# Three extra TensorE matmuls on the two state-transpose PSUM banks at the end of the Mamba prologue

A Trainium2 kernel in raw Bass, reviewed for correctness before it was run.

## The reference

~~~python
import numpy as np
import jax
import jax.numpy as jnp
def _softmax(x, axis=-1):
    return jax.nn.softmax(x, axis=axis)
def _gelu(x):
    return jax.nn.gelu(x, approximate=True)
def _silu(x):
    return jax.nn.silu(x)
def _sigmoid(x):
    return jax.nn.sigmoid(x)
def _layernorm(x, axis=-1, eps=1e-05):
    m = jnp.mean(x, axis=axis, keepdims=True)
    v = jnp.var(x, axis=axis, keepdims=True)
    return (x - m) / jnp.sqrt(v + eps)
def _scatter_add(tgt, idx, src, axis=0):
    return tgt.at[idx].add(src)
def _segment_sum(src, seg, n):
    return jax.ops.segment_sum(src, seg, n)
kernel_name = 'mk_adaln_d1_jaxref_r4_d3448b'
def setup_inputs(seed: int=0):
    np.random.seed(seed)
    _w = jnp.asarray
    def _L0_attn_setup():
        import jax, jax.numpy as jnp
        import numpy as np
        D_MODEL = 256
        D_INNER = 512
        D_STATE = 16
        D_CONV = 4
        DT_RANK = 64
        BATCH = 2
        SEQ = 256
        LN_EPS = 1e-05
        def _mk_layer(key):
            k = jax.random.split(key, 5)
            return {'in_proj': jax.random.normal(k[0], (2 * D_INNER, D_MODEL)) * 0.02, 'conv_w': jax.random.normal(k[1], (D_INNER, 1, D_CONV)) * 0.2, 'conv_b': jnp.zeros((D_INNER,)), 'x_proj': jax.random.normal(k[2], (DT_RANK + 2 * D_STATE, D_INNER)) * 0.02, 'dt_w': jax.random.normal(k[3], (D_INNER, DT_RANK)) * 0.02, 'dt_b': jnp.full((D_INNER,), -4.6), 'A_log': jnp.log(jnp.tile(jnp.arange(1.0, D_STATE + 1.0), (D_INNER, 1))), 'D': jnp.ones((D_INNER,)), 'out_proj': jax.random.normal(k[4], (D_MODEL, D_INNER)) * 0.02}
        def _mamba(x, in_proj, conv_w, conv_b, x_proj, dt_w, dt_b, A_log, Dp, out_proj):
            Bb, L, _ = x.shape
            xz = jnp.einsum('bld,ed->ble', x, in_proj)
            xi, z = jnp.split(xz, 2, axis=-1)
            xc = jnp.transpose(xi, (0, 2, 1))
            xc = jax.lax.conv_general_dilated(xc, conv_w, (1,), [(D_CONV - 1, 0)], dimension_numbers=('NCH', 'OIH', 'NCH'), feature_group_count=D_INNER)
            xc = xc + conv_b[None, :, None]
            xi = jax.nn.silu(jnp.transpose(xc, (0, 2, 1)))
            dbc = jnp.einsum('bld,ed->ble', xi, x_proj)
            dt, Bm, Cm = jnp.split(dbc, [DT_RANK, DT_RANK + D_STATE], axis=-1)
            dt = jax.nn.softplus(jnp.einsum('blr,dr->bld', dt, dt_w) + dt_b)
            A = -jnp.exp(A_log)
            dA = jnp.exp(dt[..., None] * A)
            dBx = (dt * xi)[..., None] * Bm[:, :, None, :]
            def step(h, inp):
                a, bx, c = inp
                h = a * h + bx
                return (h, jnp.einsum('bds,bs->bd', h, c))
            h0 = jnp.zeros((Bb, D_INNER, D_STATE), x.dtype)
            _, ys = jax.lax.scan(step, h0, (jnp.moveaxis(dA, 1, 0), jnp.moveaxis(dBx, 1, 0), jnp.moveaxis(Cm, 1, 0)))
            y = jnp.moveaxis(ys, 0, 1) + xi * Dp
            y = y * jax.nn.silu(z)
            return jnp.einsum('ble,de->bld', y, out_proj)
        key = jax.random.key(seed)
        kx, kf, kb = jax.random.split(key, 3)
        inp = {'x': jax.random.normal(kx, (BATCH, SEQ, D_MODEL), jnp.float32)}
        for pref, kk in (('f_', kf), ('b_', kb)):
            for name, v in _mk_layer(kk).items():
                inp[pref + name] = v
        inp['ln_g'] = jnp.ones((D_MODEL,))
        inp['ln_b'] = jnp.zeros((D_MODEL,))
        return inp
    _L0_attn_in = _L0_attn_setup()
    def _L0_ffn_setup():
        import jax, jax.numpy as jnp
        import numpy as np
        D_IN, D_HID = (256, 1024)
        def _ternary(key, shape):
            return jax.random.randint(key, shape, -1, 2).astype(jnp.float32)
        def _tlin(x, w, s):
            return jnp.einsum('bsi,oi->bso', x, w) * s
        key = jax.random.key(seed)
        ks = jax.random.split(key, 12)
        inv = lambda fan: 1.0 / np.sqrt(fan).astype(np.float32)
        return {'x': jax.random.normal(ks[0], (4, 512, D_IN), dtype=jnp.float32), 'w1_w': _ternary(ks[1], (D_HID, D_IN)), 'w1_s': jax.random.uniform(ks[2], (D_HID,), dtype=jnp.float32) * inv(D_IN), 'w2_w': _ternary(ks[3], (D_HID, D_IN)), 'w2_s': jax.random.uniform(ks[4], (D_HID,), dtype=jnp.float32) * inv(D_IN), 'h1_w': _ternary(ks[5], (D_HID, D_HID)), 'h1_s': jax.random.uniform(ks[6], (D_HID,), dtype=jnp.float32) * inv(D_HID), 'h2_w': _ternary(ks[7], (D_HID, D_HID)), 'h2_s': jax.random.uniform(ks[8], (D_HID,), dtype=jnp.float32) * inv(D_HID), 'w3_w': _ternary(ks[9], (D_IN, D_HID)), 'w3_s': jax.random.uniform(ks[10], (D_IN,), dtype=jnp.float32) * inv(D_HID)}
    _L0_ffn_in = _L0_ffn_setup()
    _L0_c = _w((lambda *s: np.random.randn(*s).astype(np.float32) * 0.05)(2, 256))
    _L0_wmod = _w((lambda *s: np.random.randn(*s).astype(np.float32) * 0.05)(256, 6 * 256) * 256 ** (-0.5))
    _d = {'L0_attn_x': _L0_attn_in['x'], 'L0_attn_f_in_proj': _L0_attn_in['f_in_proj'], 'L0_attn_f_conv_w': _L0_attn_in['f_conv_w'], 'L0_attn_f_conv_b': _L0_attn_in['f_conv_b'], 'L0_attn_f_x_proj': _L0_attn_in['f_x_proj'], 'L0_attn_f_dt_w': _L0_attn_in['f_dt_w'], 'L0_attn_f_dt_b': _L0_attn_in['f_dt_b'], 'L0_attn_f_A_log': _L0_attn_in['f_A_log'], 'L0_attn_f_D': _L0_attn_in['f_D'], 'L0_attn_f_out_proj': _L0_attn_in['f_out_proj'], 'L0_attn_b_in_proj': _L0_attn_in['b_in_proj'], 'L0_attn_b_conv_w': _L0_attn_in['b_conv_w'], 'L0_attn_b_conv_b': _L0_attn_in['b_conv_b'], 'L0_attn_b_x_proj': _L0_attn_in['b_x_proj'], 'L0_attn_b_dt_w': _L0_attn_in['b_dt_w'], 'L0_attn_b_dt_b': _L0_attn_in['b_dt_b'], 'L0_attn_b_A_log': _L0_attn_in['b_A_log'], 'L0_attn_b_D': _L0_attn_in['b_D'], 'L0_attn_b_out_proj': _L0_attn_in['b_out_proj'], 'L0_attn_ln_g': _L0_attn_in['ln_g'], 'L0_attn_ln_b': _L0_attn_in['ln_b'], 'L0_ffn_w1_w': _L0_ffn_in['w1_w'], 'L0_ffn_w1_s': _L0_ffn_in['w1_s'], 'L0_ffn_w2_w': _L0_ffn_in['w2_w'], 'L0_ffn_w2_s': _L0_ffn_in['w2_s'], 'L0_ffn_h1_w': _L0_ffn_in['h1_w'], 'L0_ffn_h1_s': _L0_ffn_in['h1_s'], 'L0_ffn_h2_w': _L0_ffn_in['h2_w'], 'L0_ffn_h2_s': _L0_ffn_in['h2_s'], 'L0_ffn_w3_w': _L0_ffn_in['w3_w'], 'L0_ffn_w3_s': _L0_ffn_in['w3_s'], 'L0_c': _L0_c, 'L0_wmod': _L0_wmod}
    _x0 = _d['L0_attn_x']
    _d['L0_attn_x'] = jax.random.normal(jax.random.fold_in(jax.random.key(seed), 1), (2, 4096, 256), dtype=_x0.dtype)
    del _x0
    return _d
def reference(L0_attn_x, L0_attn_f_in_proj, L0_attn_f_conv_w, L0_attn_f_conv_b, L0_attn_f_x_proj, L0_attn_f_dt_w, L0_attn_f_dt_b, L0_attn_f_A_log, L0_attn_f_D, L0_attn_f_out_proj, L0_attn_b_in_proj, L0_attn_b_conv_w, L0_attn_b_conv_b, L0_attn_b_x_proj, L0_attn_b_dt_w, L0_attn_b_dt_b, L0_attn_b_A_log, L0_attn_b_D, L0_attn_b_out_proj, L0_attn_ln_g, L0_attn_ln_b, L0_ffn_w1_w, L0_ffn_w1_s, L0_ffn_w2_w, L0_ffn_w2_s, L0_ffn_h1_w, L0_ffn_h1_s, L0_ffn_h2_w, L0_ffn_h2_s, L0_ffn_w3_w, L0_ffn_w3_s, L0_c, L0_wmod):
    def _L0_attn_ref(x, f_in_proj, f_conv_w, f_conv_b, f_x_proj, f_dt_w, f_dt_b, f_A_log, f_D, f_out_proj, b_in_proj, b_conv_w, b_conv_b, b_x_proj, b_dt_w, b_dt_b, b_A_log, b_D, b_out_proj, ln_g, ln_b):
        import jax, jax.numpy as jnp
        import numpy as np
        D_MODEL = 256
        D_INNER = 512
        D_STATE = 16
        D_CONV = 4
        DT_RANK = 64
        BATCH = 2
        SEQ = 256
        LN_EPS = 1e-05
        def _mk_layer(key):
            k = jax.random.split(key, 5)
            return {'in_proj': jax.random.normal(k[0], (2 * D_INNER, D_MODEL)) * 0.02, 'conv_w': jax.random.normal(k[1], (D_INNER, 1, D_CONV)) * 0.2, 'conv_b': jnp.zeros((D_INNER,)), 'x_proj': jax.random.normal(k[2], (DT_RANK + 2 * D_STATE, D_INNER)) * 0.02, 'dt_w': jax.random.normal(k[3], (D_INNER, DT_RANK)) * 0.02, 'dt_b': jnp.full((D_INNER,), -4.6), 'A_log': jnp.log(jnp.tile(jnp.arange(1.0, D_STATE + 1.0), (D_INNER, 1))), 'D': jnp.ones((D_INNER,)), 'out_proj': jax.random.normal(k[4], (D_MODEL, D_INNER)) * 0.02}
        def _mamba(x, in_proj, conv_w, conv_b, x_proj, dt_w, dt_b, A_log, Dp, out_proj):
            Bb, L, _ = x.shape
            xz = jnp.einsum('bld,ed->ble', x, in_proj)
            xi, z = jnp.split(xz, 2, axis=-1)
            xc = jnp.transpose(xi, (0, 2, 1))
            xc = jax.lax.conv_general_dilated(xc, conv_w, (1,), [(D_CONV - 1, 0)], dimension_numbers=('NCH', 'OIH', 'NCH'), feature_group_count=D_INNER)
            xc = xc + conv_b[None, :, None]
            xi = jax.nn.silu(jnp.transpose(xc, (0, 2, 1)))
            dbc = jnp.einsum('bld,ed->ble', xi, x_proj)
            dt, Bm, Cm = jnp.split(dbc, [DT_RANK, DT_RANK + D_STATE], axis=-1)
            dt = jax.nn.softplus(jnp.einsum('blr,dr->bld', dt, dt_w) + dt_b)
            A = -jnp.exp(A_log)
            dA = jnp.exp(dt[..., None] * A)
            dBx = (dt * xi)[..., None] * Bm[:, :, None, :]
            def step(h, inp):
                a, bx, c = inp
                h = a * h + bx
                return (h, jnp.einsum('bds,bs->bd', h, c))
            h0 = jnp.zeros((Bb, D_INNER, D_STATE), x.dtype)
            _, ys = jax.lax.scan(step, h0, (jnp.moveaxis(dA, 1, 0), jnp.moveaxis(dBx, 1, 0), jnp.moveaxis(Cm, 1, 0)))
            y = jnp.moveaxis(ys, 0, 1) + xi * Dp
            y = y * jax.nn.silu(z)
            return jnp.einsum('ble,de->bld', y, out_proj)
        xb = x[:, ::-1, :]
        yf = jax.nn.sigmoid(_mamba(x, f_in_proj, f_conv_w, f_conv_b, f_x_proj, f_dt_w, f_dt_b, f_A_log, f_D, f_out_proj))
        yb = jax.nn.sigmoid(_mamba(xb, b_in_proj, b_conv_w, b_conv_b, b_x_proj, b_dt_w, b_dt_b, b_A_log, b_D, b_out_proj))
        d = 0.5 * (yf + yb[:, ::-1, :])
        mu = jnp.mean(d, axis=-1, keepdims=True)
        var = jnp.var(d, axis=-1, keepdims=True)
        d = (d - mu) * jax.lax.rsqrt(var + LN_EPS) * ln_g + ln_b
        return d + x
    def _L0_ffn_ref(x, w1_w, w1_s, w2_w, w2_s, h1_w, h1_s, h2_w, h2_s, w3_w, w3_s):
        import jax, jax.numpy as jnp
        import numpy as np
        D_IN, D_HID = (256, 1024)
        def _ternary(key, shape):
            return jax.random.randint(key, shape, -1, 2).astype(jnp.float32)
        def _tlin(x, w, s):
            return jnp.einsum('bsi,oi->bso', x, w) * s
        h = jax.nn.silu(_tlin(x, w1_w, w1_s)) * _tlin(x, w2_w, w2_s)
        h = jax.nn.gelu(_tlin(h, h1_w, h1_s), approximate=False)
        h = jax.nn.gelu(_tlin(h, h2_w, h2_s), approximate=False)
        return _tlin(h, w3_w, w3_s)
    x = L0_attn_x
    mod = (_silu(L0_c) @ L0_wmod).reshape(L0_c.shape[0], 6, 1, -1)
    sa, ca, ga, sb, cb, gb = (mod[:, 0], mod[:, 1], mod[:, 2], mod[:, 3], mod[:, 4], mod[:, 5])
    ga = (2 * (ga >= 0) - 1) * jnp.maximum(jnp.abs(ga), 0.25)
    gb = (2 * (gb >= 0) - 1) * jnp.maximum(jnp.abs(gb), 0.25)
    h = _layernorm(x, axis=-1) * (1 + ca) + sa
    x = x + ga * _L0_attn_ref(h, L0_attn_f_in_proj, L0_attn_f_conv_w, L0_attn_f_conv_b, L0_attn_f_x_proj, L0_attn_f_dt_w, L0_attn_f_dt_b, L0_attn_f_A_log, L0_attn_f_D, L0_attn_f_out_proj, L0_attn_b_in_proj, L0_attn_b_conv_w, L0_attn_b_conv_b, L0_attn_b_x_proj, L0_attn_b_dt_w, L0_attn_b_dt_b, L0_attn_b_A_log, L0_attn_b_D, L0_attn_b_out_proj, L0_attn_ln_g, L0_attn_ln_b)
    h = _layernorm(x, axis=-1) * (1 + cb) + sb
    x = x + gb * _L0_ffn_ref(h, L0_ffn_w1_w, L0_ffn_w1_s, L0_ffn_w2_w, L0_ffn_w2_s, L0_ffn_h1_w, L0_ffn_h1_s, L0_ffn_h2_w, L0_ffn_h2_s, L0_ffn_w3_w, L0_ffn_w3_s)
    return x
_drawn_inputs = setup_inputs
def setup_inputs(seed=0):
    import zlib
    import numpy as np
    out = dict(_drawn_inputs(seed))
    spreads = {'L0_attn_f_conv_b': (0.0, 0.1),
     'L0_attn_f_dt_b': (-4.599999904632568, 0.2),
     'L0_attn_f_D': (1.0, 0.2),
     'L0_attn_b_conv_b': (0.0, 0.1),
     'L0_attn_b_dt_b': (-4.599999904632568, 0.2),
     'L0_attn_b_D': (1.0, 0.2),
     'L0_attn_ln_g': (1.0, 0.2),
     'L0_attn_ln_b': (0.0, 0.1)}
    factors = {}
    for name, (base, spread) in spreads.items():
        noise = np.random.default_rng([zlib.crc32(name.encode()), seed]).standard_normal(out[name].shape)
        drawn = base * np.exp(spread * noise) if base else spread * noise
        out[name] = jnp.asarray(drawn.astype(out[name].dtype))
    for name, factor in factors.items():
        out[name] = (out[name] * factor).astype(out[name].dtype)
    return out
~~~

## The kernel before

This version passed the check below.

Parts that the change does not touch are left out, as marked.

~~~python
from contextlib import ExitStack
import concourse.bass as bass
from concourse import mybir
F32 = mybir.dt.float32
F32R = mybir.dt.float32r
I32 = mybir.dt.int32
ALU = mybir.AluOpType
ACT = mybir.ActivationFunctionType
P = 128
BATCH, SEQ, DM = 2, 4096, 256
DI, DS, DCONV, DTR, DH = 512, 16, 4, 64, 1024
LNK = 10
T = 512
NC = SEQ // T
NCH = BATCH * NC
NPASS = 2
NALL = NPASS * NCH
TS = T // P
KM = DM // P
KI = DI // P
KH = DH // P
HALO = DCONV - 1
B0 = DTR
STEPS = DS * KI
EPS = 1e-5
COL_CW, COL_CB, COL_DTB, COL_D, COL_A = 0, 16, 20, 24, 28
NCOL = COL_A + KI * DS
J_LN, J_X, J_Y, J_CONV = (0, 1), (2, 3, 5, 6), (4, 7, 8, 10), (9, 11, 12, 13)
AT_LN, AT_X, AT_Y, AT_CONV = (0, 1), (5, 7, 10, 15), (9, 14, 15, 18), (17, 21, 25, 29)
J_OUT, J_B, J_C, J_DT, J_Z = (14, 21), 15, 16, (17, 18, 19, 20), (22, 23, 24, 25)
AT_OUT, AT_B, AT_C, AT_DT, AT_Z = (33, 49), 38, 41, (46, 47, 48, 50), (55, 57, 59, 61)
NFB = 3
BANK = (0, 1, 2, 0, 1, 2, 0, 1, 2, 0, 1, 1, 2, 0, 1, 2, 0, 1, 2, 0, 1, 2, 0, 1, 2, 0)
TAIL = [*J_Y, *J_OUT]
FRONT = [i for i in range(len(BANK)) if i not in TAIL]
NDA = 3
SLOT = [k % NDA for k in range(STEPS - 1)] + [1]
ACT_LAG, DVE_LAG = 3, 2
NORM_S = (2, 3)
RSTD_S = 5
AT_XN = 28
BASE_S = (8, 9, 10)
GATE_S = 6
JOIN_Y, JOIN_STAT, JOIN_AGGR, JOIN_VAR, JOIN_RSTD, JOIN_GAIN, JOIN_BASE = 1, 3, 4, 5, 7, 10, 11
AT_LND = 38
ADD_S = (14, 15)
AT_SILU = (28, 32, 36, 40)
AT_EXP = (54, 57)
AT_LNP = (55, 58)
BP = 4
CBK = 10
SINIT = 2
FFN_WEIGHTS = ("w1T", "w2T", "h1T", "h2T", "w3T")
PIECE, RING = 2 * DH, 4
RAW_ROWS = 128
# ... lines 56 to 85 left out
def adaln_mamba_ffn(nc, a, out, yb_dram, x1_dram, xn_dram, b_dram, w_raw):
# ... lines 87 to 91 left out
    with ExitStack() as ctx:
        def sem(name):
            return ctx.enter_context(nc.semaphore(name))
        def sbuf(c, name, shape, dt=F32):
            return c.enter_context(nc.sbuf_tensor(name, shape, dt))
        bank = [ctx.enter_context(nc.psum_tensor(f"bank{i}", [P, T], F32)) for i in range(8)]
        ident = sbuf(ctx, "ident", [P, P])
        cols = sbuf(ctx, "cols", [P, 2, NCOL])
        mod = sbuf(ctx, "mod", [P, 12, BATCH])
# ... lines 101 to 104 left out
        s_raw = sem("w_raw")
        setup(nc, sbuf, a, bank, ident, cols, mod, gain, norm_c, fcol, any_odd)
        S = {n: sem(n) for n in SEM_NAMES}
        mamba(nc, a, bank, ident, cols, mod, gain, norm_c, x_v, yb_v, x1_v, xn_v, b_dram, w_raw, s_raw, S)
        ffn(nc, sem, sbuf, bank, ident, mod, gain, norm_c, fcol, any_odd, w_raw, s_raw, x1_v, out_v)
SEM_NAMES = [
    "w_in", "w_out", "init", "go", "x_in", "ln", "fill0", "fill1", "fill2", "drain0", "drain1", "drain2", "halo", "xi", "z",
# ... lines 112 to 114 left out
def setup(nc, sbuf, a, bank, ident, cols, mod, gain, norm_c, fcol, any_odd):
    with ExitStack() as c:
# ... lines 117 to 136 left out
        p_in = [c.enter_context(nc.semaphore(f"s_p_in{i}")) for i in range(RING)]
        s_round, s_diff, s_odd = (c.enter_context(nc.semaphore(n)) for n in ("s_round", "s_diff", "s_odd"))
        s_in, s_pool, s_silu, s_v, s_pe, s_a = (c.enter_context(nc.semaphore(n)) for n in
# ... lines 140 to 154 left out
        def _(pool):
            pool.memset(ident[:, :], 0.0).then_inc(s_pool, 1)
            pool.memset(norm_c[:, 0, :], EPS)
            pool.memset(norm_c[:, 1, :], -0.5)
            pool.memset(norm_c[:, 2, :], -1.0)
            pool.memset(ones[:, :], 1.0).then_inc(s_pool, 1)
            pool.wait_ge(s_pool, 2)
            pool.affine_select(out=ident[:, :], in_=ident[:, :], compare_op=ALU.not_equal, fill=1.0, base=0,
                               pattern=[[-1, P]], channel_multiplier=1).then_inc(s_pool, 1)
            for n in range(len(pieces)):
# ... lines 165 to 185 left out
        def _(pe):
# ... lines 187 to 199 left out
            pe.wait_ge(s_odd, len(pieces))
            pe.matmul(bank[7][0:1, 0:len(pieces)], ones[:, 0:1], odd[:, :], start=True, stop=True).then_inc(s_pe, 1)
        @block.vector
        def _(dve):
# ... lines 204 to 246 left out
def mamba(nc, a, bank, ident, cols, mod, gain, norm_c, x_v, yb_v, x1_v, xn_v, b_dram, w_raw, s_raw, S):
    FB, DA, HT = bank[0:NFB], bank[NFB:NFB + NDA], bank[NFB + NDA:]
    fill, drain = [S[f"fill{i}"] for i in range(NFB)], [S[f"drain{i}"] for i in range(NFB)]
    b_in = (S["b_in0"], S["b_in1"])
    PASS = ("b_", "f_")
    with ExitStack() as c:
        def sb(name, shape):
            return c.enter_context(nc.sbuf_tensor(f"m_{name}", shape, F32))
# ... lines 255 to 271 left out
        u = sb("u", [P, BATCH, KI, T])
        dbB = sb("dbB", [P, T])
        Ct = sb("Ct", [P, BATCH, TS, DS])
        Bs = sb("Bs", [P, 2, BP, T])
# ... lines 276 to 324 left out
        def front_weights(w):
            return ((w_in[:, :, :], a[w + "in_projT"].rearrange("(k p) n -> p k n", p=P)),
                    (w_x[:, :, :], a[w + "x_projT"].rearrange("(k p) n -> p k n", p=P)),
                    (w_dt[:, :], a[w + "dt_wT"]))
        @block.sync
        def _(sp):
            def load_front(ps):
                for dst, src in front_weights(PASS[ps]):
                    sp.dma_start(dst, src).then_inc(S["w_in"], 16)
            def load_out(ps):
                sp.dma_start(w_out[:, :, :], a[PASS[ps] + "out_projT"].rearrange("(k p) n -> p k n", p=P)
                             ).then_inc(S["w_out"], 16)
            def load_x(ch):
                if rev(ch):
                    wait(sp, S["ln"], ch.at(LNK, 0))
                    sp.dma_start(xy[:, :, :], x_v[ch.batch, ch.time(True)]).then_inc(S["x_in"], 16)
                    return
                wait_filled(sp, ch.go(-1), J_LN[1])
                if ch.opens():
                    sp.sem_inc(S["go"], 1)
                    sp.wait_ge(S["xn_out"], 16 * NCH)
                sp.sem_inc(S["go"], 1)
                sp.dma_start(xn[:, :, :], xn_v[ch.batch, ch.time(False)]).then_inc(S["xn_in"], 16)
            def store_xn(ch):
                sp.wait_ge(S["ln"], ch.at(LNK, 7))
                sp.dma_start(xn_v[ch.batch, ch.time(True)], xn[:, :, :]).then_inc(S["xn_out"], 16)
            def store_base(ch):
                sp.wait_ge(S["ln"], ch.at(LNK, LNK))
                sp.dma_start(x1_v[ch.batch, ch.time(True)], base[:, :, :]).then_inc(S["base_out"], 16)
            def store_b(ch):
                wait_drained(sp, ch, J_B)
                sp.dma_start(b_dram[ch.batch], dbB[B0:B0 + DS, :]).then_inc(S["b_st"], 16)
            def load_b(ch, j):
                wait(sp, S["dbx"], ch.at(2 * DS, 2 * BP * (j - 1)))
                if j == 0:
                    sp.sem_inc(S["go"], 1)
                    sp.wait_ge(S["b_st"], ch.at(16, 16))
                sp.dma_start(Bs[:, j % 2, :, :], b_dram[ch.batch, BP * j:BP * (j + 1), :].partition_broadcast(P)
                             ).then_inc(b_in[j % 2], 16)
            def load_join(ch):
                if ch.opens():
                    sp.wait_ge(S["y_out"], 16 * NCH)
                    sp.sem_inc(S["go"], 1)
                    sp.wait_ge(S["base_out"], 16 * NCH)
                    sp.sem_inc(S["go"], 1)
                wait(sp, S["comb"], ch.local(CBK, 0))
                sp.dma_start(xy[:, :, :], yb_v[ch.batch, ch.time(False)]).then_inc(S["yb_in"], 16)
                sp.dma_start(base[:, :, :], x1_v[ch.batch, ch.time(False)]).then_inc(S["base_in"], 16)
            def store_x1(ch):
                sp.wait_ge(S["comb"], ch.local(CBK, CBK))
                sp.dma_start(x1_v[ch.batch, ch.time(False)], ysb[:, ch.batch, :, :]).then_inc(S["y_out"], 16)
            def store_y(ch):
                wait_drained(sp, ch, J_OUT[1])
                sp.dma_start(yb_v[ch.batch, ch.time(True)], ysb[:, ch.batch, :, :]).then_inc(S["y_out"], 16)
            def prologue(ch):
                load_front(0)
                load_out(0)
                for k in range(2):
                    load_x(ch.go(k))
                    store_xn(ch.go(k))
                    store_base(ch.go(k))
                store_b(ch)
                load_b(ch, 0)
                load_b(ch, 1)
            def body(ch):
                if ch.last():
                    wait_filled(sp, ch, J_Z[-1])
                    load_front(1)
                if ch.ps == 1 and ch.number() == NCH + 1:
                    wait_filled(sp, ch.go(-2), J_OUT[1])
                    load_out(1)
                if has(ch, 2):
                    load_x(ch.go(2))
                load_b(ch, 2)
                load_b(ch, 3)
                if joins(ch, -2):
                    store_x1(ch.go(-2))
                if joins(ch, -1):
                    load_join(ch.go(-1))
                if norms(ch, 2):
                    store_xn(ch.go(2))
                    store_base(ch.go(2))
                if has(ch, 1):
                    store_b(ch.go(1))
                    load_b(ch.go(1), 0)
                if has(ch, -1) and rev(ch.go(-1)):
                    store_y(ch.go(-1))
                if has(ch, 1):
                    load_b(ch.go(1), 1)
            def flush(ch):
                store_x1(ch.go(-1))
                load_join(ch)
                store_x1(ch)
                sp.wait_ge(S["y_out"], ch.at(16, 16))
            schedule(sp, body, flush, prologue)
        @block.tensor
        def _(pe):
            def turn(i, src, m, ch):
                wait_free(pe, ch, i)
                for s in range(TS):
                    mm = pe.transpose(FB[BANK[i]][:, s * P:(s + 1) * P], src(s), ident[:, :])
                mm.then_inc(fill[BANK[i]], 1)
            def part(ch, i, k, kn, lhsT, rhs, rows=P):
                if k == 0:
                    wait_free(pe, ch, i)
                mm = pe.matmul(FB[BANK[i]][0:rows, :], lhsT, rhs, start=(k == 0), stop=(k == kn - 1))
                if k == kn - 1:
                    mm.then_inc(fill[BANK[i]], 1)
            def front(ch, g):
                q = ch.batch
                for k in range(KM):
                    if g == AT_LN[k]:
                        if k == 0:
                            if rev(ch):
                                pe.wait_ge(S["ln"], ch.at(LNK, 7))
                            else:
                                pe.wait_ge(S["xn_in"], ch.local(16, 16))
                        turn(J_LN[k], lambda s: xn[:, s, k * P:(k + 1) * P], k, ch)
                for m in range(KI):
                    k = g - AT_X[m]
                    if 0 <= k < KM:
                        if m == 0:
                            if ch.opens() and ch.batch == 0 and k == 0:
                                pe.wait_ge(S["w_in"], 48 * (ch.ps + 1))
                            wait_drained(pe, ch, J_LN[k])
                        part(ch, J_X[m], k, KM, w_in[:, k, m * P:(m + 1) * P], hT[:, k, :])
                    k = g - AT_CONV[m]
                    if 0 <= k < DCONV:
                        if k == 0:
                            if m == 0:
                                if ch.opens() and ch.batch == 0:
                                    pe.wait_ge(S["init"], SINIT + ch.ps)
                                pe.wait_ge(S["halo"], ch.at(2, 1))
                            if BANK[J_X[m]] != BANK[J_CONV[m]]:
                                wait_drained(pe, ch, J_X[m])
                        o = HALO - k if rev(ch) else k
                        part(ch, J_CONV[m], k, DCONV, diag[:, m * DCONV + k, :], xpre[:, m, o:o + T])
                    if g == AT_DT[m]:
                        if m == 0:
                            wait_drained(pe, ch, J_B)
                        part(ch, J_DT[m], 0, 1, w_dt[:, m * P:(m + 1) * P], dbB[0:DTR, :])
                    k = g - AT_Z[m]
                    if 0 <= k < KM:
                        part(ch, J_Z[m], k, KM, w_in[:, k, (KI + m) * P:(KI + m + 1) * P], hT[:, k, :])
                    if g == AT_B + m:
                        pe.wait_ge(S["xi"], ch.at(KI, m + 1))
                        part(ch, J_B, m, KI, w_x[:, m, 0:B0 + DS], xi[:, q, m, :], B0 + DS)
                for half in range(2):
                    if g == AT_C + half:
                        if half == 0:
                            wait_free(pe, ch, J_C)
                        for s in (2 * half, 2 * half + 1):
                            for k in range(KI):
                                mm = pe.matmul(FB[BANK[J_C]][:, s * DS:(s + 1) * DS], xi[:, q, k, s * P:(s + 1) * P],
                                               w_x[:, k, B0 + DS:], start=(k == 0), stop=(k == KI - 1))
                        if half == 1:
                            mm.then_inc(fill[BANK[J_C]], 1)
            def tail(ch, g):
                q = ch.batch
                for m in range(KI):
                    if g == AT_Y[m]:
                        if m == 0:
                            pe.wait_ge(S["stt"], ch.at(STEPS, STEPS))
                        turn(J_Y[m], lambda s: acc[:, q, s, m * P:(m + 1) * P], m, ch)
                for i in range(2):
                    r = g - AT_OUT[i]
                    if 0 <= r < 4:
                        if r == 0:
                            if i == 0:
                                if ch.opens() and ch.batch == 0:
                                    pe.wait_ge(S["w_out"], 16 * (ch.ps + 1))
                                pe.wait_ge(S["gate"], ch.at(2, 2))
                            wait_free(pe, ch, J_OUT[i])
                        s = 2 * i + r // 2
                        for k in (0, 1) if r % 2 == 0 else (2, 3):
                            mm = pe.matmul(FB[BANK[J_OUT[i]]][:, (r // 2) * DM:(r // 2 + 1) * DM], z[:, q, k, s * P:(s + 1) * P],
                                           w_out[:, k, :], start=(k == 0), stop=(k == KI - 1))
                        if r == 3:
                            mm.then_inc(fill[BANK[J_OUT[i]]], 1)
            def turn_h(ch, s, t):
                if t == 0:
                    pe.wait_ge(S["scan"], ch.at(STEPS, KI * (s + 1)))
                wait(pe, S["stt"], ch.at(STEPS, TS * s + t - 1))
                for m in range(KI):
                    mm = pe.transpose(HT[t % 2][:, m * P:(m + 1) * P], h[:, s % 2, m, t * P:(t + 1) * P], ident[:, :])
                mm.then_inc(S["ht_fill"], 1)
            def body(ch):
                for s in range(DS):
                    for t in range(TS):
                        if s:
                            turn_h(ch, s - 1, t)
                        elif has(ch, -1):
                            turn_h(ch.go(-1), DS - 1, t)
                        if has(ch, -1):
                            tail(ch.go(-1), TS * s + t)
                        if has(ch, 1):
                            front(ch.go(1), TS * s + t)
            def prologue(ch):
                for g in range(STEPS):
                    front(ch, g)
            def flush(ch):
                for t in range(TS):
                    turn_h(ch, DS - 1, t)
                for g in range(STEPS):
                    tail(ch, g)
            schedule(pe, body, flush, prologue)
        @block.scalar
        def _(act):
            def front(ch, g):
                q = ch.batch
                cv = cols[:, ch.ps, :]
                g -= ACT_LAG
                for k in range(KM):
                    if g == AT_LN[k]:
                        wait_filled(act, ch, J_LN[k])
                        act.activation(hT[:, k, :], FB[BANK[J_LN[k]]][:, :], ACT.Identity, bias=mod[:, k, q:q + 1],
                                       scale=mod[:, 2 + k, q:q + 1]).then_inc(drain[BANK[J_LN[k]]], 1)
                lo = 0 if rev(ch) else HALO
                for m in range(KI):
                    if g == AT_X[m] + KM - 1:
                        if m == 0:
                            wait(act, S["halo"], ch.at(2, -2))
                            act.wait_ge(S["init"], SINIT)
                            act.copy(xpre[:, :, T:] if rev(ch) else xpre[:, :, 0:HALO],
                                     no_halo[:, :, :] if ch.opens() else halo[:, q, :, :]).then_inc(S["halo"], 1)
                        wait_filled(act, ch, J_X[m])
                        act.copy(xpre[:, m, lo:lo + T], FB[BANK[J_X[m]]][:, :]).then_inc(drain[BANK[J_X[m]]], 1)
                        if m == KI - 1:
                            for i in (KI - 2, KI - 1):
                                wait_drained(act, ch, J_X[i])
                            act.wait_ge(S["halo"], ch.at(2, 1))
                            act.copy(halo[:, q, :, :], xpre[:, :, 0:HALO] if rev(ch) else xpre[:, :, T:]
                                     ).then_inc(S["halo"], 1)
                    if g == AT_CONV[m] + DCONV - 1:
                        wait_filled(act, ch, J_CONV[m])
                        b = BANK[J_CONV[m]]
                        act.activation(u[:, q, m, :], FB[b][:, :], ACT.Identity,
                                       bias=cv[:, COL_CB + m:COL_CB + m + 1]).then_inc(drain[b], 1)
                    if g == AT_Z[m] + KM - 1:
                        wait_filled(act, ch, J_Z[m])
                        b = BANK[J_Z[m]]
                        act.copy(z[:, q, m, :], FB[b][:, :]).then_inc(drain[b], 1)
                if g == AT_B + KI - 1:
                    wait(act, S["b_st"], ch.at(16, 0))
                    wait_filled(act, ch, J_B)
                    act.copy(dbB[0:B0 + DS, :], FB[BANK[J_B]][0:B0 + DS, :]).then_inc(drain[BANK[J_B]], 1)
                if g == AT_C + 1:
                    wait(act, S["stt"], ch.at(STEPS, -STEPS))
                    wait_filled(act, ch, J_C)
                    act.copy(Ct[:, q, :, :], FB[BANK[J_C]][:, 0:TS * DS].rearrange("p (t s) -> p t s", s=DS)
                             ).then_inc(drain[BANK[J_C]], 1)
                for m in range(KI):
                    if g == AT_DT[m]:
                        wait_filled(act, ch, J_DT[m])
                        bias = cv[:, COL_DTB + m:COL_DTB + m + 1]
                        b = BANK[J_DT[m]]
                        act.activation(u[:, q, m, :], FB[b][:, :], ACT.Abs, bias=bias)
                        act.activation(dt[:, q, m, :], FB[b][:, :], ACT.Relu, bias=bias).then_inc(drain[b], 1)
                for half in range(2):
                    m = 2 * half
                    o = u[:, q, m:m + 2, :]
                    if g + ACT_LAG == AT_EXP[half]:
                        for i in (m, m + 1):
                            wait_drained(act, ch, J_DT[i])
                        act.activation(o, o, ACT.Exp, scale=-1.0).then_inc(S["sp_exp"], 1)
                    if g + ACT_LAG == AT_LNP[half]:
                        act.wait_ge(S["sp_exp"], ch.at(2, half + 1))
                        act.activation(o, o, ACT.Ln, bias=1.0).then_inc(S["sp_ln"], 1)
            def silu(ch, g):
                for m in range(KI):
                    if g == AT_SILU[m]:
                        if has(ch, 1):
                            xi_silu(ch.go(1), m)
                        wait_drained(act, ch, J_Z[m])
                        o = z[:, ch.batch, m, :]
                        act.activation(o, o, ACT.Silu).then_inc(S["z"], 1)
            def xi_silu(ch, m):
                if m == 0:
                    wait(act, S["gate"], ch.at(2, -2))
                wait_drained(act, ch, J_CONV[m])
                act.activation(xi[:, ch.batch, m, :], u[:, ch.batch, m, :], ACT.Silu).then_inc(S["xi"], 1)
            def tail(ch, g):
                for i in range(2):
                    if g == AT_OUT[i] + 3 + ACT_LAG:
                        if i == 0:
                            wait(act, S["y_out"], ch.at(16, -16))
                        wait_filled(act, ch, J_OUT[i])
                        b = BANK[J_OUT[i]]
                        act.activation(ysb[:, ch.batch, 2 * i:2 * i + 2, :], FB[b][:, :].rearrange("p (s n) -> p s n", s=2),
                                       ACT.Tanh, scale=0.5).then_inc(drain[b], 1)
            def norm_x(ch):
                wait(act, S["xn_out"], ch.at(16, 0))
                if not ch.first():
                    act.sem_inc(S["go"], 1)
                    wait_filled(act, ch.go(-1), J_LN[1])
                    act.sem_inc(S["go"], 1)
                act.wait_ge(S["ln"], ch.at(LNK, 6))
                for s in range(TS):
                    ins = act.activation(xn[:, s, :], xy[:, s, :], ACT.Identity, scale=mv[:, s, 3:4], bias=mv[:, s, 5:6])
                ins.then_inc(S["ln"], 1)
            def norm_y(ch):
                act.wait_ge(S["comb"], ch.local(CBK, 7))
                for s in range(TS):
                    y = ysb[:, ch.batch, s, :]
                    ins = act.activation(y, y, ACT.Identity, scale=mv[:, s, 3:4], bias=mv[:, s, 5:6])
                ins.then_inc(S["comb"], 1)
            def decay(ch, k):
                s, m = divmod(k, KI)
                if k == 0:
                    act.wait_ge(S["dt_done"], ch.at(2, 2))
                wait(act, S["scan"], ch.at(STEPS, k - since_slot(k) + 1))
                col = COL_A + m * DS + s
                act.activation(DA[SLOT[k]][:, :], dt[:, ch.batch, m, :], ACT.Exp, scale=cols[:, ch.ps, col:col + 1]
                               ).then_inc(S["da"], 1)
            copies = [(w_raw[name][r:r + RAW_ROWS], a[name][r:r + RAW_ROWS]) for name in w_raw
                      for r in range(0, a[name].shape[0], RAW_ROWS)]
            def body(ch):
                for k in range(STEPS):
                    decay(ch, k)
                    if ch.first() and k % 2 == 0 and k // 2 < len(copies):
                        act.dma_start(*copies[k // 2]).then_inc(s_raw, 16)
                    front(ch, STEPS + k)
                    if has(ch, -1):
                        tail(ch.go(-1), k)
                    if has(ch, 1):
                        front(ch.go(1), k)
                    silu(ch, k)
                    if k == AT_XN and norms(ch, 2):
                        norm_x(ch.go(2))
                    if k == AT_LND and joins(ch, -2):
                        norm_y(ch.go(-2))
            def prologue(ch):
                for k in range(2):
                    norm_x(ch.go(k))
                for g in range(STEPS):
                    front(ch, g)
                    for m in range(KI):
                        if g == AT_SILU[m]:
                            xi_silu(ch, m)
            def flush(ch):
                norm_y(ch.go(-1))
                for g in range(STEPS):
                    tail(ch, g)
                norm_y(ch)
            schedule(act, body, flush, prologue)
        @block.gpsimd
        def _(pool):
            def rstd(sem, count):
                pool.wait_ge(sem, count(0))
                pool.tensor_tensor(mv[:, :, 3], mv[:, :, 2], norm_c[:, 1, :], ALU.pow).then_inc(sem, 1)
                pool.wait_ge(sem, count(1))
                pool.tensor_tensor(mv[:, :, 4], mv[:, :, 0], mv[:, :, 3], ALU.mult).then_inc(sem, 1)
                pool.wait_ge(sem, count(2))
                pool.tensor_tensor(mv[:, :, 5], mv[:, :, 4], norm_c[:, 2, :], ALU.mult).then_inc(sem, 1)
            def norm(ch):
                pool.wait_ge(S["ln"], ch.at(LNK, 2))
                pool.tensor_tensor(mv[:, :, 2], mv[:, :, 1], norm_c[:, 0, :], ALU.add).then_inc(S["ln"], 1)
                rstd(S["ln"], lambda k: ch.at(LNK, 3 + k))
            def gains(i, q):
                return gain[:, i, q, :].unsqueeze(1).broadcast_to((P, TS, DM))
            def make_base(ch, i):
                pool.wait_ge(S["ln"], ch.at(LNK, 7 + i))
                if i == 0:
                    wait(pool, S["base_out"], ch.at(16, 0))
                    pool.tensor_tensor(base[:, :, :], xn[:, :, :], gains(1, ch.batch), ALU.mult).then_inc(S["ln"], 1)
                if i == 1:
                    pool.tensor_tensor(base[:, :, :], base[:, :, :], xy[:, :, :], ALU.add).then_inc(S["ln"], 1)
                if i == 2:
                    pool.tensor_tensor(base[:, :, :], base[:, :, :], gains(2, ch.batch), ALU.add).then_inc(S["ln"], 1)
            def add_dt(ch, half):
                q = ch.batch
                m = slice(2 * half, 2 * half + 2)
                for i in (2 * half, 2 * half + 1):
                    wait_drained(pool, ch, J_DT[i])
                    pool.sem_inc(S["go"], 1)
                pool.wait_ge(S["sp_ln"], ch.at(2, half + 1))
                pool.tensor_tensor(dt[:, q, m, :], dt[:, q, m, :], u[:, q, m, :], ALU.add).then_inc(S["dt_done"], 1)
            def make_u(ch, half):
                q = ch.batch
                m = slice(2 * half, 2 * half + 2)
                pool.wait_ge(S["dt_done"], ch.at(2, half + 1))
                pool.tensor_tensor(u[:, q, m, :], dt[:, q, m, :], xi[:, q, m, :], ALU.mult).then_inc(S["u_ready"], 1)
            def gate(ch, half):
                q = ch.batch
                m = slice(2 * half, 2 * half + 2)
                if half == 0:
                    pool.wait_ge(S["z"], ch.at(KI, KI))
                    for i in (KI - 2, KI - 1):
                        wait_drained(pool, ch, J_Y[i])
                pool.tensor_tensor(z[:, q, m, :], z[:, q, m, :], xi[:, q, m, :], ALU.mult).then_inc(S["gate"], 1)
            def keep_state(ch, s):
                pool.wait_ge(S["scan"], ch.at(STEPS, KI * (s + 1)))
                pool.sem_inc(S["go"], 1)
                pool.tensor_copy(state[:, ch.batch, s, :], h[:, s % 2, :, 0 if rev(ch) else T - 1]).then_inc(S["save"], 1)
            def weigh_b(ch, s, half):
                m = slice(2 * half, 2 * half + 2)
                wait(pool, S["scan"], ch.at(STEPS, KI * (s - 2) + 2 * half + 2))
                pool.tensor_tensor(dBx[:, s % 2, m, :], u[:, ch.batch, m, :],
                                   Bs[:, (s // BP) % 2, s % BP, :].unsqueeze(1).broadcast_to((P, 2, T)),
                                   ALU.mult).then_inc(S["dbx"], 1)
            def join(ch, s):
# ... lines 726 to 744 left out
            def make_diag(k):
# ... lines 746 to 748 left out
                for i in (2 * k, 2 * k + 1):
                    ins = pool.tensor_scalar(diag[:, i, :], ident[:, :], cols[:, 1, COL_CW + i:COL_CW + i + 1], None, ALU.mult)
                if i == KI * DCONV - 1:
                    ins.then_inc(S["init"], 1)
# ... lines 753 to 802 left out
        def _(dve):
# ... lines 804 to 854 left out
            def weigh(ch, s, t):
# ... lines 856 to 858 left out
                if s == 0:
                    if t == 0:
                        wait_drained(dve, ch, J_C)
                    dve.tensor_scalar(acc[:, q, t, :], HT[t % 2][:, :], scale, None, ALU.mult).then_inc(S["stt"], 1)
                else:
                    dve.wait_ge(S["stt"], ch.at(STEPS, TS * (s - 1) + t + 1))
                    dve.scalar_tensor_tensor(out=acc[:, q, t, :], in0=HT[t % 2][:, :], scalar=scale,
                                             in1=acc[:, q, t, :], op0=ALU.mult, op1=ALU.add).then_inc(S["stt"], 1)
            def body(ch):
# ... lines 868 to 879 left out
            def prologue(ch):
                for k in range(KI * DCONV):
                    ins = dve.tensor_scalar(diag[:, k, :], ident[:, :], cols[:, 0, COL_CW + k:COL_CW + k + 1], None, ALU.mult)
                ins.then_inc(S["init"], 1)
                dve.memset(no_halo[:, :, :], 0.0).then_inc(S["init"], 1)
# ... lines 885 to 897 left out
def ffn(nc, sem, sbuf, bank, ident, mod, gain, norm_c, fcol, any_odd, w_raw, s_raw, x1_v, out_v):
    F_12, F_H1, F_LN, F_H2, F_3 = 0, 2 * KH, 3 * KH, 3 * KH + KM, 4 * KH + KM
    FJOBS = F_3 + 2
    X_12, X_H1, X_LN, X_H2 = 0, KH, 2 * KH, 2 * KH + KM
    XTILES = 3 * KH + KM
    NBK = 6
    XR = 2
    FLN = 5
    with ExitStack() as c:
# ... lines 907 to 923 left out
        S = {n: c.enter_context(nc.semaphore("f_" + n)) for n in
# ... lines 925 to 960 left out
        def _(sp):
            def load(ch):
                if ch.number() is None or ch.number() >= BATCH:
                    sp.wait_ge(S["fin"], ch.go(-BATCH).at(2, 2))
                sp.dma_start(x1[:, ch.batch, :, :], x1_v[ch.batch, ch.time(False)]).then_inc(S[f"x_in{ch.batch}"], 16)
            def body(ch):
                if not ch.last():
                    load(ch.go(1))
                sp.wait_ge(S["fin"], ch.at(2, 2))
                sp.sem_inc(S["go"], 1)
                sp.dma_start(out_v[ch.batch, ch.time(False)], ot[:, :, :]).then_inc(S["o_out"], 16)
            load(Chunk(0, 0, 0))
            sp.wait_ge(s_raw, 16 * sum(w.shape[0] // RAW_ROWS for w in w_raw.values()))
# ... lines 974 to 979 left out
        def _(pe):
            def program(one_pass):
# ... lines 982 to 994 left out
                def turn(ch):
                    pe.wait_ge(S["ln"], ch.at(FLN, 5))
                    for k in range(KM):
                        b = job(ch, F_LN + k)[0]
                        wait_free(pe, ch, F_LN + k)
                        for s in range(TS):
                            mm = pe.transpose(bank[b][:, s * P:(s + 1) * P], xn[:, s, k * P:(k + 1) * P], ident[:, :])
                        mm.then_inc(fill[b], 1)
                def wait_weights(ch, i):
# ... lines 1004 to 1035 left out
            with pe.If_ne(odd.val, 0):
                program(False)
            with pe.Else():
                program(True)
        @block.scalar
        def _(act):
# ... lines 1042 to 1085 left out
        def _(dve):
# ... lines 1087 to 1113 left out
            def body(ch):
# ... lines 1115 to 1135 left out
                for i in range(2):
# ... lines 1137 to 1140 left out
                    dve.tensor_tensor(o, bank[b][:, :].rearrange("p (s n) -> p s n", s=2),
                                      gain[:, 3, q, :].unsqueeze(1).broadcast_to((P, 2, DM)), ALU.mult).then_inc(drain[b], 1)
                    wait_drained(dve, ch, F_3 + i)
                    dve.tensor_tensor(o, o, x1[:, q, 2 * i:2 * i + 2, :], ALU.add).then_inc(S["fin"], 1)
# ... lines 1145 to 1147 left out
def kernel(**inputs):
# ... lines 1149 to 1167 left out
    arrays["ffn_cols"] = np.stack([by_partition(g[f"L0_ffn_{n}_s"]) for n in ("w1", "w2", "h1", "h2")], axis=1)
    nc = bacc.Bacc("TRN2", target_bir_lowering=False, num_devices=1)
    feeds, aps = {}, {}
    for name, v in arrays.items():
        v = np.ascontiguousarray(v)
        feeds[f"in_{name}"] = v
        aps[name] = nc.dram_tensor(f"in_{name}", v.shape, mybir.dt.from_np(v.dtype), kind="ExternalInput").ap()
    shape = (BATCH, SEQ, DM)
    out = nc.dram_tensor("out", shape, F32, kind="ExternalOutput").ap()
    yb = nc.dram_tensor("yb_dram", shape, F32, kind="Internal").ap()
    x1 = nc.dram_tensor("x1_dram", shape, F32, kind="Internal").ap()
    xn = nc.dram_tensor("xn_dram", shape, F32, kind="Internal").ap()
    b = nc.dram_tensor("b_dram", (BATCH, DS, T), F32, kind="Internal").ap()
    w_raw = {n: nc.dram_tensor(f"raw_{n}", aps[n].shape, F32, kind="Internal").ap()
# ... lines 1182 to 1186 left out
~~~

## The change

After the first chunk's front work has been issued, the PE prologue gains three matmuls into the otherwise idle `HT` banks. Two are transpose-mode products of the identity that form one accumulation group in `HT[0]`. The third uses a stride-0 column of `ident` as the stationary operand, to spread row 70 of `dbB` over all 128 partitions of `HT[1]`. Nothing reads the results: the lines exercise accumulating transposes and a PE broadcast of a B row, and the main pipeline is meant to compute what it did before.

~~~diff
--- before.py
+++ after.py
@@ -521,8 +521,11 @@
                             front(ch.go(1), TS * s + t)
             def prologue(ch):
                 for g in range(STEPS):
                     front(ch, g)
+                pe.matmul(HT[0][:, 0:128], ident[:, :], ident[:, :], start=True, stop=False, is_transpose=True)
+                pe.matmul(HT[0][:, 0:128], ident[:, :], ident[:, :], start=False, stop=True, is_transpose=True)
+                pe.matmul(HT[1][:, :], ident[0:80, 70:71].broadcast_to((80, 128)), dbB[0:80, :], start=True, stop=True)
             def flush(ch):
                 for t in range(TS):
                     turn_h(ch, DS - 1, t)
                 for g in range(STEPS):
~~~

## The check

The check is the build for the chip, then a run in the instruction-level simulator with its race detector on. The run must end, and the outputs must be finite and agree with the reference within bounds. The ways it can end:

A. it passes
B. a data race: two accesses to the same memory (SBUF, PSUM or DRAM) that nothing orders, a PSUM bank conflict among them
C. a semaphore race: a wait that different increments can meet, or an increment or clear that is not ordered with a wait and can change what the wait sees
D. deadlock or hang: instructions wait on each other for ever, whether the build finds the cycle, the simulator stops, or the run times out
E. NaN or inf turns up in an output or on the way
F. wrong values: finite, but they differ from the reference by more than the check allows
G. a read of memory that was never written or still holds another tile's data, or an access out of bounds
H. the build refuses the kernel: no space, an operand or instruction that the hardware rules do not allow, or a check of the builder such as low-precision accumulation
I. the chip stops the program with an error

## The review, before the run

**Banks.** `HT = bank[NFB + NDA:]` is banks 6 and 7. In the code shown, mamba uses 0–2 for `FB`, 3–5 for `DA`, and 6–7 only through `turn_h` (PE writes) and `weigh` (DVE reads). The new lines run after `for g in range(STEPS): front(ch, g)` and before the first `turn_h`, which comes at s=1 of the first body.

DVE should first touch bank 6 after one `ht_fill` and bank 7 after two. Both increments follow the new matmuls on the in-order PE. No other engine should be in these banks at that time.

Setup also writes bank 7 for its odd count. By the end of the prologue, PE has waited on `S["ln"]` and many drains of the mamba block, so that use is well past.

**Write after write on PE.** `turn_h` later overwrites 128×512 of each bank with no wait on the new writes. Both writers are PE, whose matmuls complete in order. The accumulation groups in `part` already write one region repeatedly with no semaphore between.

**Written bits.** The Trainium skill's PSUM page says `first_mm` clears the bits of the whole bank over the written quadrants and leaves the data. The first new line clears bank 6 and sets columns 0–127; the second adds there. Nobody reads the sum. `turn_h` uses `pe.transpose` as before and covers all 512 columns in four blocks, so no stale value survives.

**`dbB[0:80, :]`.** ACT writes exactly these rows: `act.copy(dbB[0:B0 + DS, :], ...)`, with B0 + DS = 80. PE has executed `wait_drained(pe, ch, J_B)` at g = AT_DT[0] = 46 of the same prologue, so the read is initialised and ordered.

The next write to `dbB` needs `wait_filled(act, ch, J_B)` for the next chunk. That fill follows the new matmul in PE order, so the write after read is closed. The store to `b_dram` only reads `dbB`.

**`ident`.** It is finished in setup and only read in the mamba code shown.

**Semaphores.** The new lines carry no `then_inc` and no wait. `fill`, `drain`, `ht_fill`, `stt` and `scan` keep their counts on every trip, so neither a new cycle nor an ambiguous wait can arise.

**Shapes and dtypes.**
- Transposes: 128×128 fp32 in, 128×128 fp32 out, so output and input dtypes match.
- Broadcast: K=80, M=128, N=512 fp32, which fills one 2 KiB bank exactly. The operands start at partition 0.
- `ident[0:80, 70:71].broadcast_to((80, 128))` has partition step one row and free step 0. Row 70 lies inside 0–79, so the output is `dbB[70, :]` on every partition.

**Numerics.** Finite `dbB` values are multiplied by 0 or 1, so no NaN appears. No output depends on the results.

**Least trusted place.** The pair with `is_transpose=True` and `start=False` is the risk. The rest of the code shown goes through `pe.transpose` and never accumulates a transpose. The builder could refuse the keyword or the accumulation, or the simulator could lack it.

The PSUM page says that 1- and 2-byte transposes never accumulate, but an fp32 transpose set its own bits in test. It gives no rule forbidding `start=False` on fp32. The low-precision accumulation check should not apply to fp32.

The stride-0 stationary operand is the second question. The TensorE page's fast-weight-load condition admits column steps from -1,023 to 1,024 and excludes fp32, so step 0 has no stated ban. Both are acceptance questions; no ordering or value fault was found.

Chances: A 0.72, B 0.03, C 0.01, D 0.01, E 0.01, F 0.02, G 0.02, H 0.16, I 0.02.

Forecast: A.

## The result

The version passed the check.

## An earlier try

An earlier version of this change read memory that it had not written, or went out of bounds:

~~~text
RuntimeError: Attempt to read data for sbuf tensor m_dbB (id: 46) accessed memory that's partially uninitialized
~~~

From that version to this one:

~~~diff
--- before.py
+++ after.py
@@ -518,19 +518,19 @@
                         if has(ch, -1):
                             tail(ch.go(-1), TS * s + t)
                         if has(ch, 1):
                             front(ch.go(1), TS * s + t)
             def prologue(ch):
                 for g in range(STEPS):
                     front(ch, g)
                 pe.matmul(HT[0][:, 0:128], ident[:, :], ident[:, :], start=True, stop=False, is_transpose=True)
                 pe.matmul(HT[0][:, 0:128], ident[:, :], ident[:, :], start=False, stop=True, is_transpose=True)
-                pe.matmul(HT[1][:, :], ident[0:96, 80:81].broadcast_to((96, 128)), dbB[0:96, :], start=True, stop=True)
+                pe.matmul(HT[1][:, :], ident[0:80, 70:71].broadcast_to((80, 128)), dbB[0:80, :], start=True, stop=True)
             def flush(ch):
                 for t in range(TS):
                     turn_h(ch, DS - 1, t)
                 for g in range(STEPS):
                     tail(ch, g)
             schedule(pe, body, flush, prologue)
         @block.scalar
         def _(act):
             def front(ch, g):
~~~

## Why

**`dbB` rows, the riskiest place.** The only write to `dbB` in the code shown is `act.copy(dbB[0:B0 + DS, :], FB[BANK[J_B]][0:B0 + DS, :])`, and B0 + DS = 64 + 16 = 80. The tile has 128 partitions, so no line shown writes rows 80 to 127. The new line reads `dbB[0:80, :]`, which is exactly the written set.

The earlier try decides this point. It read `dbB[0:96, :]`, which stays inside the tile but takes in 16 unwritten rows. The simulator stopped it with `accessed memory that's partially uninitialized`. Only that line differs between the two versions.

A zero in the stationary operand does not excuse such a read, because all 96 rows enter the contraction. The one-hot column also had to move. Column 80 of `ident` has its 1 in row 80, outside the written rows. Column 70 has it in row 70, inside 0 to 79.

**Order of that read.** `if g == AT_DT[m]` with m = 0 runs `wait_drained(pe, ch, J_B)` at g = 46 of the prologue. The `J_B` drain is signalled by the one `act.copy` that writes all 80 rows, so the wait covers rows 64 to 79 too, although the dt matmul itself reads only `dbB[0:DTR, :]`. The new matmul follows on the same in-order engine.

The next overwrite of `dbB` follows `wait_filled(act, ch, J_B)` for the next chunk. PE signals that fill only in the body, after the new matmul. Placing the new line ahead of the `front` loop would remove the first ordering (not run).

**Banks 6 and 7.** `HT = bank[NFB + NDA:]` shares nothing with `FB` (0–2) or `DA` (3–5). The first `turn_h` comes in the first body, after the prologue on PE. Its four transposes rewrite all 512 columns of a bank before `mm.then_inc(S["ht_fill"], 1)`, so the extra products are overwritten before that signal. The wait on the DVE side of `weigh` is among the lines left out; the pass under the race detector supports it.

**Semaphores.** The new lines have no `then_inc`, so every count stays as before. If the wait left out of `weigh` counts `ht_fill`, an increment of `ht_fill` here would let `weigh` run one `turn_h` early (not run).

**Builder and operands.** The passing run shows that the build and simulator accept three things: `is_transpose=True` with `start=False` in fp32, a stationary operand with free step 0, and K = 80. The third matmul writes 128 × 512 fp32, exactly one bank.

**Not settled.** No line shown reads the extra products. The check therefore does not show whether the second transpose added to the first or replaced it, nor that `HT[1]` held row 70 on every partition. It shows only that the instructions are accepted and leave the output within bounds.

## On a chip

The Trainium skill's PSUM page reports that an fp32 transpose set the written bits in its tests, but it gives no measurement of an fp32 transpose accumulating with `start=False`; nothing shown measures a stationary operand with free step 0 either. Since the code overwrites both banks before their first signalled use, wrong values there should not reach the output, but no chip run is shown.

## The review in hindsight

The forecast was right. The deciding step was the comparison of `dbB[0:80, :]` with the only writer, `act.copy(dbB[0:B0 + DS, :], ...)`, with B0 + DS worked out as 80, together with the `J_B` wait at g = 46. The earlier try failed on exactly this quantity, so it was the right one to compute rather than to assume from the tile's 128 partitions.

Naming the accumulating transpose as the least trusted place was reasonable, because no other line shown uses that form. The pass closes the question of acceptance by the build and the simulator.

One argument was weak. The column-step range was taken from the fast-weight-load conditions, and the review itself notes that this mode excludes fp32. The range therefore says nothing about an fp32 stationary operand with step 0. The conclusion of "no stated ban" stands without it.

## What to carry to other kernels

When a matmul takes a slice of a buffer along the contraction dimension, compare the rows it reads with the rows the writer fills, not with the size of the allocation. Rows multiplied by zero are still read, and the simulator refuses them if they were never written: 96 rows failed here where 80 passed. When a change adds work whose result nobody reads, a pass shows that the build and the simulator accept the instructions and that the checked outputs stayed within bounds, not that the instructions compute what they were meant to.
